# A change to a kernel

A Trainium2 kernel in Tile. Each change is traced through the code before it is run; then its result is given, and at the end why.

## The inputs

The reference program's inputs, by name, type and shape:

~~~text
x: float32 [16, 64, 64, 128]
L0_conv_wf0: float32 [128, 128]
L0_conv_uf0: float32 [128, 128]
L0_conv_bf0: float32 [128]
L0_conv_wf1: float32 [128, 128]
L0_conv_uf1: float32 [128, 128]
L0_conv_bf1: float32 [128]
L0_conv_wi: float32 [128, 128]
L0_conv_ui: float32 [128, 128]
L0_conv_bi: float32 [128]
L0_conv_wo: float32 [128, 128]
L0_conv_uo: float32 [128, 128]
L0_conv_bo: float32 [128]
L0_conv_wc: float32 [128, 128]
L0_conv_uc: float32 [128, 128]
L0_conv_bc: float32 [128]
L1_attn_gamma: float32 [128]
L1_attn_beta: float32 [128]
L1_attn_w_qkv: float32 [128, 384]
L1_attn_w_out: float32 [128, 128]
L1_attn_b_out: float32 [128]
L1_attn_conv_w: float32 [8, 1, 33, 1]
L1_ffn_W: float32 [128, 128]
L1_ffn_V: float32 [128, 128]
L1_ffn_gamma: float32 [128]
L1_ffn_beta: float32 [128]
~~~

## The kernel

This version passes the check below. Parts that the changes do not touch are left out, as marked.

~~~python
from contextlib import ExitStack
import concourse.bass as bass
import concourse.tile as tile
from concourse import bass_isa, mybir
from concourse.masks import make_identity
from concourse._compat import with_exitstack
F32 = mybir.dt.float32
AF = mybir.ActivationFunctionType
ALU = mybir.AluOpType
AX = mybir.AxisListType
PSUM = bass.MemoryType.PSUM
DRAM = bass.MemoryType.DRAM
P = 128
STEPS = 32
HALF = STEPS // 2
AHEAD = 7
PLACE = (0, 2, 1, 3, 2, 0, 3, 1)
EPS = 1e-5
def inv_std(nc, pool, out, var, mhalf, tag):
    p, n = var.shape
    ve = pool.tile([P, n], F32, tag=f"{tag}_ve", name=f"{tag}_ve")
    nc.gpsimd.tensor_scalar(ve[:p], var, EPS, None, ALU.add)
    nc.gpsimd.tensor_tensor(out, ve[:p], mhalf[:p, :n], ALU.pow)
def group_stats(nc, tc, x, ident, mhalf, gmean, grstd, aside):
    B, D0, D1, F = x.shape
    N = D0 * D1
    K = N // P
    GS = 4
    LAST = 2
    with ExitStack() as ctx:
        cp = ctx.enter_context(tc.tile_pool(name="gs_c", bufs=1))
        ld = ctx.enter_context(tc.tile_pool(name="gs_ld", bufs=12))
        sp = ctx.enter_context(tc.tile_pool(name="gs_s", bufs=2))
        ps = ctx.enter_context(tc.tile_pool(name="gs_ps", bufs=4, space=PSUM))
        ps1 = ctx.enter_context(tc.tile_pool(name="gs_ps1", bufs=1, space=PSUM))
        avg = cp.tile([P, P], F32, name="gs_avg")
# ... lines 37 to 44 left out
        def images(b0, b1):
            v = Images()
            v.b0, v.n, v.cols = b0, b1 - b0, slice(b0, b1)
            for name, w in (("mv", 2), ("dev", 1), ("ve", 1)):
                setattr(v, name, cp.tile([P, v.n, w], F32, name=f"gs_{name}{b0}"))
            return v
        def centre(v, copy, eng):
            mg = ps1.tile([P, B], F32, tag="mg", name="gs_mg")[:, : v.n]
            dev = v.dev[:, :, 0]
            nc.tensor.matmul(mg, avg, v.mv[:, :, 0], start=True, stop=True)
            copy(gmean[:, v.cols], mg)
            eng.tensor_tensor(dev, v.mv[:, :, 0], gmean[:, v.cols], ALU.subtract)
            eng.tensor_tensor(dev, dev, dev, ALU.mult)
            eng.tensor_tensor(dev, dev, v.mv[:, :, 1], ALU.add)
        def spread(v, copy):
            vg = ps1.tile([P, B], F32, tag="vg", name="gs_vg")[:, : v.n]
            ve = v.ve[:, :, 0]
            nc.tensor.matmul(vg, avg, v.dev[:, :, 0], start=True, stop=True)
            copy(ve, vg)
            nc.gpsimd.tensor_scalar(ve, ve, EPS, None, ALU.add)
            nc.gpsimd.tensor_tensor(grstd[:, v.cols], ve, mhalf[:, : v.n], ALU.pow)
        first, last = images(0, B - LAST), images(B - LAST, B)
        for b in range(B):
            v = first if b < last.b0 else last
            rows = x[b].rearrange("i j f -> (i j) f").rearrange("(p k) f -> p k f", k=K)
            st = sp.tile([P, K // 4, 6], F32, tag="st", name="gs_st")
            for q in range(K // 4):
                if q % 2 == 0:
                    xb = ld.tile([P, 8, F], F32, tag="xb", name="gs_xb")
                    nc.sync.dma_start(out=xb, in_=rows[:, 4 * q : 4 * q + 8, :])
                tp = ps.tile([P, 4, P], F32, tag="tp", name="gs_tp")
# ... lines 76 to 86 left out
def lstm_tiles(nc, cp, shape, w, u, bias):
    B, D0, F = shape
    S = 2
    HB = B // S
    KT = D0 * HB // P
    wt, ut, bt = [], [], []
    for g in range(5):
        a = cp.tile([P, P], F32, name=f"ls_w{g}")
        nc.scalar.dma_start(out=a, in_=w[g])
        wt.append(a)
        a = cp.tile([P, P], F32, name=f"ls_u{g}")
        nc.scalar.dma_start(out=a, in_=u[g])
        ut.append(a)
        a = cp.tile([P, 1], F32, name=f"ls_b{g}")
        nc.scalar.dma_start(out=a, in_=bias[g].rearrange("(p o) -> p o", o=1))
        bt.append(a)
    hs = [cp.tile([P, S, D0 + 1, HB], F32, name=f"ls_h{k}") for k in range(2)]
    cs = [cp.tile([P, S, D0 + 1, HB], F32, name=f"ls_cell{k}") for k in range(2)]
    for a in (*hs, *cs):
        nc.vector.memset(a, 0.0)
    xs = [cp.tile([P, KT, F], F32, name=f"ls_xt{k}") for k in range(AHEAD + 4)]
    for a in xs:
        nc.gpsimd.memset(a, 0.0)
    rows = [cp.tile([P, KT, 2 * F + 4], F32, name=f"ls_tt{k}") for k in range(7)]
    for a in rows:
        nc.vector.memset(a[:, :, F : F + 4], 1.0)
    moments = [cp.tile([P, KT, 2], F32, name=f"ls_mv{k}") for k in range(len(rows))]
    for a in moments:
        nc.vector.memset(a, 1.0)
    later = cp.tile([P, P // HB], F32, name="ls_later")
# ... lines 117 to 121 left out
def lstm_grid(nc, tc, x, fixed, stats, ident, mhalf, gmean, grstd, t1, acc):
    B, D0, D1, F = x.shape
    S = 2
    HB = B // S
    T = P // HB
    NC = D0 * HB
    KT = NC // P
    xv = x.rearrange("b i j f -> (i j) b f")
    tv = t1.rearrange("b n f -> n b f")
    with ExitStack() as ctx:
# ... lines 132 to 148 left out
            def part(a, first):
                return a[:, s0:s1, first : first + v.n].rearrange("p s c b -> p s (c b)")
# ... lines 151 to 159 left out
        def view(v, a):
            return a[:, v.off : v.off + v.cols].rearrange("p (s x) -> p s x", s=v.ns)
        def span(v, s, i, c):
            n = (v.hi - v.base) * HB
            return slice((s - v.s0) * n + (i - v.base) * HB, (s - v.s0) * n + (i - v.base + c) * HB)
        def inner(v, i, c):
            first = max(i, v.lo)
            r = v.d + (D1 - 1) * first
            return slice((first - i) * HB, c * HB), slice(r, r + (D1 - 1) * (i + c - first - 1) + 1, D1 - 1)
        def norm(v, a):
            return a[:, v.s0 * HB : v.s1 * HB].rearrange("p (s b) -> p s b", b=HB)[:, :, None, :].to_broadcast([P, v.ns, v.n, HB])
        def load(v, eng=nc.sync):
            for k, s, i, c in v.tiles:
                rows, cells = inner(v, i, c)
                eng.dma_start(out=v.xt[rows, k, :], in_=xv[cells, s * HB : s * HB + HB])
        def enter(vs):
            xp = ps_t.tile([P, NC], F32, tag="xp", name="ls_xp")
# ... lines 177 to 183 left out
            for v in vs:
                if v is v.first:
                    v.xn = wk.tile([P, NC], F32, tag="xn", name="ls_xn", bufs=4)
# ... lines 187 to 191 left out
        def add_states(v):
            v.hsum = wk.tile([P, NC], F32, tag="hsum", name="ls_hsum")[:, : v.cols].rearrange("p (s x) -> p s x", s=v.ns)
            nc.vector.tensor_add(v.hsum, v.hu, v.hl)
        def gate_x(v, g):
            v.z[g] = ps_z.tile([P, NC], F32, tag="z", name="ls_z")
            nc.tensor.matmul(v.z[g][:, : v.total], wt[g], v.xn[:, : v.total], start=True, stop=True)
        def gate_h(v, g):
            hin = (v.hu, v.hl)[g] if g < 2 else v.hsum
            z = v.first.z[g][:, v.off : v.off + v.cols]
            nc.tensor.matmul(view(v, v.first.z[g]), ut[g], hin, start=False, stop=True, skip_group_check=True)
            a = wk.tile([P, NC], F32, tag=f"g{g}", name=f"ls_g{g}", bufs=3)
            nc.scalar.activation(a[:, : v.cols], z, AF.Tanh if g == 4 else AF.Sigmoid, bias=bt[g])
            v.a[g] = a[:, : v.cols].rearrange("p (s x) -> p s x", s=v.ns)
        def turn(v):
            hq = ps_t.tile([P, KT, P], F32, tag="hq", name="ls_hq")
            for k, s, i, c in v.tiles:
                q = c * HB
                j = (i - v.base) * HB
                nc.tensor.transpose(hq[:q, k, :], v.rows_of[:, s - v.s0, j : j + q], ident)
            for q, k0, k1 in v.parts:
                nc.vector.tensor_add(v.tt[:q, k0:k1, 0:F], hq[:q, k0:k1, :], v.xt[:q, k0:k1, :])
        def measure(v):
            for k, s, i, c in v.tiles:
                q = c * HB
                st = sm.tile([P, 6], F32, tag="st", name="ls_st")
                nc.vector.bn_stats(st[:q], v.tt[:q, k, 0:F])
                nc.vector.bn_aggr(v.mv[:q, k, :], st[:q])
        def factors(v):
            k = len(v.tiles)
            mean, var = v.mv[:, 0:k, 0], v.mv[:, 0:k, 1]
            ve = sm.tile([P, 2, KT], F32, tag="ve", name="ls_ve")
# ... lines 223 to 233 left out
            v.nb = sm.tile([P, KT], F32, tag="nb", name="ls_nb")
            nc.gpsimd.tensor_scalar(v.tt[:, 0:k, F], mean, -1.0, None, ALU.mult)
            nc.gpsimd.tensor_tensor(v.nb[:, :k], v.tt[:, 0:k, F], v.tt[:, 0:k, F + 3], ALU.mult)
        def normalise(v):
            for k, s, i, c in v.tiles:
                q = c * HB
                nc.scalar.activation(
                    v.tt[:q, k, F + 4 :], v.tt[:q, k, 0:F], AF.Identity, bias=v.nb[:q, k : k + 1],
                    scale=v.tt[:q, k, F + 3 : F + 4],
                )
        def store(v):
            for k, s, i, c in v.tiles:
                rows, cells = inner(v, i, c)
                nc.sync.dma_start(out=tv[cells, s * HB : s * HB + HB], in_=v.tt[rows, k, :])
        def collect(v):
            for q, k0, k1 in v.parts:
                i = v.tiles[k0][2] // T
                a = acc[:q, v.s0 : v.s1, i : i + (k1 - k0) // v.ns, :]
                y = v.tt[:q, k0:k1, F + 4 :].rearrange("p (s t) f -> p s t f", s=v.ns)
                nc.vector.tensor_tensor(a, a, y, ALU.add)
# ... lines 254 to 280 left out
        def get(t):
            return units[t] if 0 <= t < len(units) else None
# ... lines 283 to 322 left out
        ):
            stats([lambda a=a: [load(v, nc.scalar) for v in units[a : min(a + 2, AHEAD)]] for a in range(0, AHEAD, 2)])
            wk = ctx.enter_context(tc.tile_pool(name="ls_wk", bufs=2, reuse_waits="tile"))
            sm = ctx.enter_context(tc.tile_pool(name="ls_sm", bufs=4, reuse_waits="tile"))
            ps_z = ctx.enter_context(tc.tile_pool(name="ls_psz", bufs=6, space=PSUM, reuse_waits="tile"))
            ps_t = ctx.enter_context(tc.tile_pool(name="ls_pst", bufs=1, space=PSUM, reuse_waits="tile"))
# ... lines 329 to 338 left out
def column(nc, pool, vec, name):
    a = pool.tile([P, 1], F32, name=name)
    nc.scalar.dma_start(out=a, in_=vec.rearrange("(p o) -> p o", o=1))
    return a
def head_mask(nc, pool, heads):
    mask = pool.tile([P, heads], F32, name="head_mask")
    nc.gpsimd.memset(mask, 1.0)
    dh = P // heads
    for base, sign in ((0, 1), (dh - 1, -1)):
        nc.gpsimd.affine_select(
            out=mask, in_=mask, compare_op=ALU.is_ge, fill=0.0, base=base,
            pattern=[[-dh * sign, heads]], channel_multiplier=sign,
        )
    return mask
def landmarks(nc, tc, acc, gamma, beta, wqkv, mask, ident, qm, km, pinvT):
    B, M = qm.shape[1], qm.shape[3]
    H = mask.shape[1]
    NP = H // 2
    ITERS = 6
    GI = 8
    NT = NP * B // GI
    FLIP = range(NT * 3 // 8)
    W = GI // 2
    E = P // NP
    halves = [slice(0, M), slice(M, P)]
    with ExitStack() as ctx:
        cp = ctx.enter_context(tc.tile_pool(name="lm_c", bufs=1))
        wk = ctx.enter_context(tc.tile_pool(name="lm_wk", bufs=4))
        ps = ctx.enter_context(tc.tile_pool(name="lm_ps", bufs=8, space=PSUM))
        def bank():
            return ps.tile([P, GI, M], F32, tag="bank", name="lm_bank")
        def wide(n):
            return [ps.tile([P, W, n], F32, tag="bank", name="lm_bank") for _ in range(2)]
        def tiles(name, n=NT):
            return [cp.tile([P, GI, M], F32, name=f"lm_{name}{k}") for k in range(n)]
        gm = cp.tile([P, 1], F32, name="lm_gm")
        nc.vector.tensor_scalar(gm, gamma, 1.0 / M, None, ALU.mult)
        side = cp.tile([P, 2], F32, name="lm_side")
        nc.vector.tensor_reduce(side, mask.rearrange("p (n j) -> p j n", j=2), AX.X, ALU.add)
        qside = cp.tile([P, 2], F32, name="lm_qside")
        nc.vector.tensor_scalar(qside, side, 0.25, None, ALU.mult)
        eye = cp.tile([P, M + 2], F32, name="lm_eye")
# ... lines 381 to 383 left out
        for v in (7.0, 15.0, 13.0):
            t = cp.tile([P, GI, M], F32, name=f"lm_eye{int(v)}")
            nc.vector.tensor_scalar(t, eye[:, None, 0:M].to_broadcast([P, GI, M]), v, None, ALU.mult)
            eyes.append(t)
        kl = cp.tile([P, B, M], F32, name="lm_kl")
        PZ = [cp.tile([P, GI, 2, M], F32, name=f"lm_pz{k}") for k in range(NT)]
        PP, X = ([a[:, :, i] for a in PZ] for i in range(2))
        XT, BD, A = (tiles(n) for n in ("xt", "b", "a"))
        PT = tiles("pt", len(FLIP))
        total = cp.tile([P, NT, GI], F32, name="lm_total")
        recip = cp.tile([P, NT, GI], F32, name="lm_recip")
        colmax = cp.tile([P, NT, 2], F32, name="lm_colmax")
        def images(w):
            return slice(w * GI, (w + 1) * GI)
        xl = [wk.tile([P, GI, M], F32, tag="xl", name="lm_xl") for w in range(B // GI)]
        def project_queries(w):
            q = bank()
            nc.tensor.matmul(q, wqkv[:, 0:P], xl[w], start=True, stop=True)
            for j in range(2):
                nc.scalar.activation(qm[:, images(w), j, :], q, AF.Copy, scale=qside[:, j : j + 1])
        def project_keys(w):
            k = bank()
            nc.tensor.matmul(k, wqkv[:, P : 2 * P], xl[w], start=True, stop=True)
            nc.vector.tensor_copy(kl[:, images(w)], k)
        def part_keys(w):
            for j in range(2):
                nc.gpsimd.tensor_scalar(km[:, images(w), j, :], kl[:, images(w)], side[:, j : j + 1], None, ALU.mult)
        def similarities(w):
            s = [bank() for n in range(NP)]
            for i in range(GI):
                for n in range(NP):
                    rows = slice(n * E, (n + 1) * E)
                    nc.tensor.matmul(
                        s[n][:, i, :], qm[rows, w * GI + i].rearrange("p j m -> p (j m)"), kl[rows, w * GI + i, :],
                        start=True, stop=True,
                    )
            return s
        def exponentials(k, s):
            mx = wk.tile([P, GI], F32, tag="mx", name="lm_mx")
            nc.vector.tensor_reduce(mx, s, AX.X, ALU.max)
            nc.vector.tensor_tensor(X[k], s, mx[:, :, None].to_broadcast([P, GI, M]), ALU.subtract)
            nc.scalar.activation(X[k], X[k], AF.Exp)
        def weights(k):
            nc.vector.tensor_reduce(total[:, k], X[k], AX.X, ALU.add)
            nc.vector.reciprocal(recip[:, k], total[:, k])
            nc.gpsimd.tensor_tensor(X[k], X[k], recip[:, k, :, None].to_broadcast([P, GI, M]), ALU.mult)
        def products(*blocks):
            for m in range(GI):
                for p, lhsT, rhs, across in blocks:
                    out = p[:, m] if not isinstance(p, list) else p[m // W][:, m % W].rearrange("p t m -> p (t m)")
                    for r in range(2):
                        nc.tensor.matmul(
                            out[halves[r ^ across]], lhsT[halves[r], m, :], rhs[halves[r], m], start=True, stop=True
                        )
        def turned(k):
            two = wide(M + 2)
            for m in range(GI):
                for r in halves:
                    nc.tensor.matmul(two[m // W][r, m % W, :], X[k][r, m, :], eye[r, :], start=True, stop=True)
            for i, p in enumerate(two):
                nc.scalar.copy(XT[k][:, i * W : (i + 1) * W], p[:, :, 0:M])
            return two
        def column_sums(k, two):
            for i, p in enumerate(two):
                nc.vector.tensor_reduce(colmax[:, k, i : i + 1], p[:, :, M], AX.X, ALU.max)
        def squares(k):
            sides = range(2 if k in FLIP else 1)
            ps_ = [bank() for i in sides]
            products(*[(ps_[i], XT[k], XT[k], i) for i in sides])
            for i in sides:
                nc.scalar.copy((PP, PT)[i][k], ps_[i])
        with tc.manual_schedule(
            engines={mybir.EngineType.PE, mybir.EngineType.DVE, mybir.EngineType.Activation, mybir.EngineType.Pool}
        ):
            for w in range(B // GI):
                p = ps.tile([P, W, P], F32, tag="bank", name="lm_bank")
# ... lines 460 to 482 left out
            top = cp.tile([P, 2], F32, name="lm_top")
# ... lines 484 to 489 left out
            zs = cp.tile([P, 3], F32, name="lm_zscale")
# ... lines 491 to 494 left out
            def eye_minus(out, i, p, it):
                nc.vector.scalar_tensor_tensor(out, p, zs[:, 1:2] if it == 0 else -1.0, eyes[i], ALU.mult, ALU.add)
            def fourth(out, p, it):
                nc.scalar.activation(out, p, AF.Copy, scale=zs[:, 2:3] if it == 0 else 0.25)
# ... lines 499 to 523 left out
            def give(k):
                w, n = divmod(k, NP)
                eng = (nc.sync, nc.gpsimd)[k % 2]
                eng.dma_start(out=pinvT[images(w), :, n * M : (n + 1) * M].rearrange("b p m -> p b m"), in_=X[k])
            F = list(FLIP)
            D = [k for k in range(NT) if k not in FLIP]
            def straight(op, k, it):
                return [(op, k, it, 0)]
            def flipped(op, k, it):
                return [(op, k, it, 1)]
            def both(k, it):
                return flipped("T", k, it) + straight("PZ", k, it)
            for it in range(ITERS):
# ... lines 537 to 543 left out
                half = [flipped("C", k, it) for k in F] + [flipped("E", k, it) for k in F[:2]]
                ends = [straight("Z" if last else "PZ", k, it) for k in D]
                slots += [a + b for a, b in zip(half, ends)]
                if last:
# ... lines 548 to 559 left out
def conv_lines(nc, pool, conv_w, dram):
    H, _, KS, _ = conv_w.shape
    T = 32
    W = T + KS - 1
    flat = dram.tile([H, T + W], F32, name="cb_flat")
    line = pool.tile([H, T + W], F32, name="cb_line")
# ... lines 566 to 568 left out
    tm = pool.tile([T, H, W], F32, name="cb_tm")
    nc.scalar.dma_start(out=tm, in_=bass.AP(tensor=flat.tensor, offset=flat.offset, ap=[[1, T], [T + W, H], [1, W]]))
    turn = pool.tile([T, T], F32, name="cb_turn")
# ... lines 572 to 576 left out
def conv_bands(nc, ps, tm, turn, bands):
    W, HH = tm.shape[2], bands.shape[1]
    t = ps.tile([P, HH, turn.shape[1]], F32, tag="t", name="cb_t")
    for h in range(tm.shape[1]):
        r = h // HH * W
        nc.tensor.matmul(t[r : r + W, h % HH, :], tm[:, h, :], turn, start=True, stop=True)
    nc.scalar.copy(bands, t)
def attention_tiles(nc, cp, sp, ps, dram, shape, values, conv_w, w_out, b_out, ffn_w, ident):
    N, F = shape
    H = conv_w.shape[0]
    M = P // 2
    DH = F // H
    C = 4
    NP = H // 2
    W2 = 2 * DH
    BF = mybir.dt.bfloat16
    tm, turn = conv_lines(nc, sp, conv_w, dram)
    bands = cp.tile([P, H // 2, W2], F32, name="bands")
    wo = cp.tile([P, F], F32, name="at_wo")
# ... lines 596 to 598 left out
    B = values.shape[0]
    none = sp.tile([DH, F], F32, name="at_none")
# ... lines 601 to 606 left out
    bo = cp.tile([P, F], F32, name="at_bo")
    nc.scalar.dma_start(out=bo, in_=b_out.rearrange("(o f) -> o f", o=1).to_broadcast([P, F]))
    wf = cp.tile([P, P], F32, name="at_wf")
    nc.scalar.dma_start(out=wf, in_=ffn_w)
    wfT = cp.tile([P, P], F32, name="at_wfT")
    ones = cp.tile([P, W2], F32, name="at_ones")
    nc.vector.memset(ones, 1.0)
    ones_b = cp.tile([P, P], BF, name="at_onesb")
    nc.vector.memset(ones_b, 1.0)
    split = cp.tile([P, NP, W2], F32, name="at_split")
    nc.vector.memset(split, 0.0)
    tops, gs = [], []
    for k in range(2):
        a = cp.tile([P, NP, W2, C], BF, name=f"at_top{k}")
        nc.vector.memset(a, 0.0)
        tops.append(a)
        a = cp.tile([P, NP, 2, DH], F32, name=f"at_g{k}")
# ... lines 624 to 626 left out
    pairs = cp.tile([P, 2, 6], F32, name="at_pairs")
    nc.gpsimd.tensor_tensor(pairs, quarters[:, 0:2], quarters[:, 2:4], ALU.add)
    six = cp.tile([P, 3, 2], F32, name="at_six")
    nc.gpsimd.tensor_tensor(six.rearrange("p k j -> p (k j)"), pairs[:, 0], pairs[:, 1], ALU.add)
    nth = cp.tile([P, 2], F32, name="at_nth")
    nc.gpsimd.tensor_tensor(nth, six[:, 0], six[:, 1], ALU.add)
    nc.gpsimd.tensor_tensor(nth, nth, six[:, 2], ALU.add)
    minus = cp.tile([P, 2, M], BF, name="at_minus")
    ident_b = cp.tile([P, P], BF, name="at_identb")
    def turn_weights():
        t = ps.tile([P, 2, P], F32, tag="t", name="fx_t")
        nc.tensor.transpose(t[:, 0, :], wf, ident)
        nc.scalar.copy(wfT, t[:, 0, :])
        nc.scalar.copy(ident_b, ident)
        nc.scalar.mul(minus, nth[:, :, None].to_broadcast([P, 2, M]), -1.0)
    jobs = [lambda: conv_bands(nc, ps, tm, turn, bands), turn_weights]
    return (bands, wo, bo, wfT, ones, ones_b, minus, ident_b, split, tops, gs), jobs
def load_rows(nc, pool, t1, b, g):
    F, GC = P, 4 * P
    a = pool.tile([P, GC // P, F], F32, tag="xh", name="at_xh", bufs=3)
    nc.sync.dma_start(out=a, in_=t1[b, g * GC : (g + 1) * GC, F + 4 :].rearrange("(k p) f -> p k f", p=P))
    return a
def attention(nc, tc, t1, gamma, beta, wqkv, ident, mhalf, fixed, xp, rows, qm, km, pinvT, vd, t2, wx, wx_stats, out):
    B, N, _ = t1.shape
    F = P
    M = km.shape[3]
    H = fixed[0].shape[1] * 2
    DH = F // H
    K = N // P
    C = 4
    Q = K // C
    NP = H // 2
    W2 = 2 * DH
    GC = C * P
    BF = mybir.dt.bfloat16
    with ExitStack() as ctx:
        big = ctx.enter_context(tc.tile_pool(name="at_big", bufs=2, reuse_waits="tile"))
        wk = ctx.enter_context(tc.tile_pool(name="at_wk", bufs=1, reuse_waits="tile"))
        sm = ctx.enter_context(tc.tile_pool(name="at_sm", bufs=2, reuse_waits="tile"))
        ps = ctx.enter_context(tc.tile_pool(name="at_ps", bufs=1, space=PSUM, reuse_waits="tile"))
        def bank(k, shape, dtype=F32):
            return ps.tile(shape, dtype, tag=f"bank{k}", name=f"at_bank{k}")
        def banks(*ks):
            return [bank(k, [P, GC]) for k in ks]
        def pair():
            return ps.tile([P, 2, GC], F32, tag="pair", name="at_pair")
        bands, wo, bo, wfT, ones, ones_b, minus, ident_b, split, tops, gs = fixed
        W = 2 * W2
        NB = GC // W2
        def quarter(n):
            return slice(n * W2, (n + 1) * W2)
        def half(j):
            return slice(j * M, (j + 1) * M)
# ... lines 680 to 683 left out
        def prepare(b):
            im = Image()
            im.b = b
            im.groups = []
            for g in range(Q):
                gr = Group()
                gr.im, gr.g = im, g
                gr.cols = slice(g * GC, (g + 1) * GC)
                im.groups.append(gr)
            return im
        def projected(im):
            im.qm = qm[:, im.b].rearrange("p j m -> p (j m)")
            im.mxq = sm.tile([P, NP, Q], F32, tag="mxq", name="at_mxq")
        def attended(im):
            im.km = km[:, im.b].rearrange("p j m -> p (j m)")
            im.PB = wk.tile([P, NP, M], F32, tag="pb", name="at_pb")
            nc.sync.dma_start(out=im.PB.rearrange("p n m -> p (n m)"), in_=pinvT[im.b])
        def load(gr):
            gr.xh = load_rows(nc, xp, t1, gr.im.b, gr.g)
        def load_sum(gr):
            gr.T = wk.tile([P, C, F + 4], F32, tag="T", name="at_T", bufs=4)
            nc.sync.dma_start(out=gr.T, in_=t1[gr.im.b, gr.cols, 0 : F + 4].rearrange("(k p) f -> p k f", p=P))
        def load_values(gr):
            gr.win = wk.tile([P, NB, F // 2], F32, tag="win", name="at_win", bufs=3)
            rows = vd[gr.im.b]
            for r in range(2):
                nc.sync.dma_start(
                    out=gr.win[half(r)],
                    in_=bass.AP(
                        tensor=rows.tensor, offset=rows.offset + gr.g * GC * F + r * (F // 2),
                        ap=[[F, W], [W2 * F, NB], [1, F // 2]],
                    ),
                )
        def carry_factors(gr):
            gr.nbt = nb = sm.tile([P, 2, C], F32, tag="nb", name="at_nb")
            nc.gpsimd.tensor_tensor(nb[:, 1], gr.T[:, :, F], gr.T[:, :, F + 2], ALU.mult)
            nc.gpsimd.tensor_scalar(nb[:, 0], gr.T[:, :, F + 2], 1.0, None, ALU.add)
        def carry(gr, c, eng):
            x, scale, bias = gr.T[:, c, 0:F], gr.nbt[:, 0, c : c + 1], gr.nbt[:, 1, c : c + 1]
            if eng is nc.scalar:
                nc.scalar.activation(x, x, AF.Identity, bias=bias, scale=scale)
            else:
                eng.tensor_scalar(x, x, scale, bias, ALU.mult, ALU.add)
        def carry_bias(gr):
            x = gr.T[:, :, 0:F]
            nc.gpsimd.tensor_tensor(x, x, bo[:, None, :].to_broadcast([P, C, F]), ALU.add)
        def turn(a, k):
            p = bank(k, [P, C, P])
            for c in range(C):
                nc.tensor.transpose(p[:, c, :], a[:, c, :], ident)
            return p.rearrange("p c n -> p (c n)")
        def turn_rows(gr):
            gr.px = turn(gr.xh, 0)
        def keep_rows(gr):
            gr.xT = wk.tile([P, GC], F32, tag="xT", name="at_xT")
            nc.scalar.activation(gr.xT, gr.px, AF.Identity, bias=beta, scale=gamma)
        def turn_output(gr):
            gr.pz = turn(gr.z, 1)
        def keep_output(gr):
            gr.zT = wk.tile([P, GC], F32, tag="zT", name="at_zT")
            nc.scalar.copy(gr.zT, gr.pz)
        def project_keys(gr):
            (gr.pk,) = banks(0)
            nc.tensor.matmul(gr.pk, wqkv[:, P : 2 * P], gr.xT, start=True, stop=True)
        def keep_keys(gr):
            gr.KT = big.tile([P, GC], F32, tag="KT", name="at_KT", bufs=Q + 1)
            nc.scalar.copy(gr.KT, gr.pk)
        def project_values(gr):
            (gr.pv,) = banks(1)
            for c in range(C):
                cs = slice(c * P, (c + 1) * P)
                nc.tensor.matmul(gr.pv[:, cs], gr.xT[:, cs], wqkv[:, 2 * P : 3 * P], start=True, stop=True)
        def keep_projected(gr):
            gr.V = big.tile([P, C, F], F32, tag="V", name="at_v", bufs=Q + 1)
            nc.scalar.copy(gr.V.rearrange("p c f -> p (c f)"), gr.pv)
            rows = vd[gr.im.b, DH + gr.g * GC : DH + (gr.g + 1) * GC, :]
            nc.sync.dma_start(out=rows.rearrange("(k p) f -> p k f", p=P), in_=gr.V)
        def project_queries(gr):
            (gr.pq,) = banks(5)
            nc.tensor.matmul(gr.pq, wqkv[:, 0:P], gr.xT, start=True, stop=True)
        def keep_queries(gr):
            gr.QT = big.tile([P, GC], F32, tag="QT", name="at_QT", bufs=2 * Q + 1)
            nc.scalar.mul(gr.QT, gr.pq, 0.25)
        def turn_split(im):
            r = bank(3, [P, P])
            nc.tensor.transpose(r, split.rearrange("p n s -> p (n s)"), ident)
            im.minus = wk.tile([P, P], BF, tag="minus", name="at_minus3")
            nc.scalar.copy(im.minus, r)
        def spread_values(im):
            g = bank(2, [P, NP, DH])
            for n in range(NP):
                for j in range(2):
                    nc.tensor.matmul(g[half(j), n], im.PB[half(j), n, :], im.AV[half(j), n], start=True, stop=True)
            im.G = gs[im.b % 2]
            nc.scalar.copy(im.G[:, :, 0, :], g)
        def greatest(gr):
            gr.s = banks(0, 1, 2, 3)
            for n in range(NP):
                nc.tensor.matmul(gr.s[n], gr.im.qm[quarter(n)], gr.KT[quarter(n)], start=True, stop=True)
        def keep_greatest(gr):
            for n in (3, 2, 1, 0):
                nc.vector.tensor_reduce(gr.im.mxq[:, n : n + 1, gr.g], gr.s[n], AX.X, ALU.max)
        def shift(im):
            mx = sm.tile([P, NP], F32, tag="mx", name="at_mx")
            nc.vector.tensor_reduce(mx, im.mxq, AX.X, ALU.max)
            part = sm.tile([P, NP], BF, tag="part", name="at_part")
            nc.gpsimd.tensor_scalar(part, mx, -1.0, None, ALU.mult)
            nc.gpsimd.tensor_copy(split[:, :, 0], part)
            nc.gpsimd.tensor_tensor(mx, mx, split[:, :, 0], ALU.add)
            part = sm.tile([P, NP], BF, tag="part", name="at_part")
            nc.gpsimd.tensor_scalar(part, mx, -1.0, None, ALU.mult)
            nc.gpsimd.tensor_copy(split[:, :, 1], part)
            nc.gpsimd.tensor_tensor(mx, mx, split[:, :, 1], ALU.add)
            nc.gpsimd.tensor_scalar(split[:, :, 2], mx, -1.0, None, ALU.mult)
        def sums(im):
            im.sums = sm.tile([P, P], F32, tag="sums", name="at_sums")
            im.total = wk.tile([P, NP, P], F32, tag="total", name="at_total", bufs=2)
        def weigh(gr):
            both = pair()
            s = (*banks(4, 5), both[:, 0], both[:, 1])
            im = gr.im
            for n in range(NP):
                nc.tensor.matmul(
                    s[n].rearrange("p (c m) -> p c m", c=C), ones_b[n * W2 : n * W2 + 3, :],
                    im.minus[n * W2 : n * W2 + 3, None, :].to_broadcast([3, C, P]), start=True, stop=False,
                )
            for c in range(C):
                for n in range(NP):
                    nc.tensor.matmul(
                        s[n][:, c * P : (c + 1) * P], gr.KT[quarter(n), c * P : (c + 1) * P],
                        im.qm[quarter(n)], start=False, stop=(c == C - 1),
                    )
            gr.s = s
        def weights(gr):
            gr.e = wk.tile([P, NP, C, P], F32, tag="e", name="at_e")
            for n in range(NP):
                nc.scalar.activation(gr.e[:, n].rearrange("p c m -> p (c m)"), gr.s[n], AF.Exp)
        def attend_values(gr, p):
            p = p[:, 0, 0:P]
            for c in range(C):
                for n in range(NP):
                    nc.tensor.matmul(
                        p[quarter(n)], gr.V[:, c, quarter(n)], gr.e[:, n, c, :],
                        start=(c == 0), stop=(c == C - 1), skip_group_check=True,
                    )
            gr.p = p
        def keep_values(gr):
            im, p = gr.im, gr.p
            if gr.g == 0:
                nc.vector.tensor_copy(im.sums, p)
            else:
                nc.vector.tensor_tensor(im.sums, p, im.sums, ALU.add)
        def add_weights(gr, cs, start=False):
            e, total = gr.e, gr.im.total
            if start:
                nc.gpsimd.tensor_tensor(total, e[:, :, cs[0], :], e[:, :, cs[1], :], ALU.add)
                cs = cs[2:]
            for c in cs:
                nc.gpsimd.tensor_tensor(total, total, e[:, :, c, :], ALU.add)
        def convolve(gr, p):
            at = p.rearrange("p k x -> p (k x)")[:, GC // 2 : GC // 2 * 3].rearrange("p (j x) -> p j x", j=2)
            for h in range(H):
                r, i = divmod(h, H // 2)
                nc.tensor.matmul(
                    at[quarter(PLACE[h]), h % 2], bands[half(r), i, :], gr.win[half(r), :, i * DH : (i + 1) * DH],
                    start=True, stop=True, skip_group_check=True,
                )
            gr.cv = at.rearrange("p j (k d) -> p j k d", d=DH)
        def gather(im):
            at = bank(2, [P, C, P])
            nc.tensor.transpose(at[:, 0, :], im.sums, ident)
            for n in range(NP):
                nc.tensor.matmul(at[:, 1, W2 * n : W2 * n + 2], im.total[:, n, :], ones[:, 0:2], start=True, stop=True)
            im.AV = sm.tile([P, NP, DH], F32, tag="av", name="at_av")
            rs = sm.tile([P, NP], F32, tag="rs", name="at_rs")
            nc.vector.reciprocal(rs, at[:, 1, :].rearrange("p (n c) -> p n c", n=NP)[:, :, 0])
            for j in range(2):
                rows = half(j)
                nc.vector.tensor_tensor(
                    im.AV[rows], at[rows, 0, :].rearrange("p (n j d) -> p n j d", n=NP, j=2)[:, :, j, :],
                    rs[rows, :, None].to_broadcast([M, NP, DH]), ALU.mult,
                )
        def compare(gr):
            gr.both = pair()
            gr.s = (*banks(4, 5), gr.both[:, 0], gr.both[:, 1])
            for c in range(C):
                for n in range(NP):
                    nc.tensor.matmul(
                        gr.s[n][:, c * P : (c + 1) * P], gr.QT[quarter(n), c * P : (c + 1) * P],
                        gr.im.km[quarter(n)], start=True, stop=True,
                    )
        def topmost(gr):
            gr.mx = sm.tile([P, NP, C, 2], F32, tag="cmx", name="at_cmx")
            for s, n, k in ((gr.s[1], 1, 1), (gr.both.rearrange("p n x -> p (n x)"), 2, 2), (gr.s[0], 0, 1)):
                nc.vector.tensor_reduce(
                    gr.mx[:, n : n + k].rearrange("p n c j -> p (n c j)"), s.rearrange("p (x m) -> p x m", m=M), AX.X, ALU.max
                )
        def part_top(gr):
            gr.top = top = tops[gr.g % 2]
            mx = gr.mx.rearrange("p n c j -> p n j c")
            nc.gpsimd.tensor_copy(top[:, :, 0:2], mx)
            nc.gpsimd.tensor_tensor(mx, mx, top[:, :, 0:2], ALU.subtract)
            nc.gpsimd.tensor_copy(top[:, :, 2:4], mx)
            nc.gpsimd.tensor_tensor(top[:, :, 4:6], mx, top[:, :, 2:4], ALU.subtract)
        def turn_top(gr):
            gr.pt = bank(2, [P, C, P], BF)
            for c in range(C):
                nc.tensor.transpose(gr.pt[:, c, :], gr.top[:, :, :, c].rearrange("p n s -> p (n s)"), ident_b)
        def keep_top(gr):
            gr.tT = wk.tile([P, GC], BF, tag="topT", name="at_topT")
            nc.scalar.copy(gr.tT, gr.pt.rearrange("p c n -> p (c n)"))
        def soften(gr):
            gr.s = banks(0, 1, 2, 3)
            m2 = minus.rearrange("p j m -> p (j m)")
            for n in range(NP):
                nc.tensor.matmul(gr.s[n], m2[quarter(n)], gr.tT[quarter(n)], start=True, stop=False)
            for n in range(NP):
                nc.tensor.matmul(gr.s[n], gr.im.km[quarter(n)], gr.QT[quarter(n)], start=False, stop=True)
        def softened(gr):
            gr.eT = wk.tile([P, NP, GC], F32, tag="eT", name="at_eT")
            for n in range(NP):
                nc.scalar.activation(gr.eT[:, n], gr.s[n], AF.Exp)
        def attend(gr):
            gr.o = banks(4, 5)
            for h in range(H):
                n, j = divmod(h, 2)
                nc.tensor.matmul(
                    gr.o[j][quarter(PLACE[h])], gr.im.G[half(j), n].rearrange("p t d -> p (t d)"), gr.eT[half(j), n, :],
                    start=True, stop=True,
                )
        def divide(gr):
            t = wk.tile([P, 2, NB, 2, DH], F32, tag="t", name="at_t")
            for j in (1, 0):
                nc.vector.transpose(t[:, j].rearrange("p k t d -> p (k t d)"), gr.o[j])
            r = sm.tile([P, 2, NB], F32, tag="r", name="at_r")
            nc.vector.reciprocal(r, t[:, :, :, 1, 0])
            gr.m = wk.tile([P, NB, 2, DH], F32, tag="m", name="at_m")
            nc.vector.tensor_tensor(
                gr.m.rearrange("p k j d -> p j k d"), t[:, :, :, 0, :], r[:, :, :, None].to_broadcast([P, 2, NB, DH]), ALU.mult
            )
        def add_convolved(gr):
            m = gr.m.rearrange("p k j d -> p j k d")
            nc.vector.tensor_tensor(m, gr.cv, m, ALU.add)
        def turn_attended(gr):
            gr.oT = wk.tile([P, GC], F32, tag="oT", name="at_oT")
            nc.vector.transpose(gr.oT, gr.m.rearrange("p k j d -> p (k j d)"))
        def output(gr):
            gr.po = bank(3, [P, C, F])
            for c in range(C):
                nc.tensor.matmul(gr.po[:, c, :], gr.oT[:, c * P : (c + 1) * P], wo, start=True, stop=True)
        def keep_sum(gr):
            gr.u = wk.tile([P, C, F], F32, tag="u", name="at_u", bufs=2)
            nc.vector.tensor_tensor(gr.u, gr.po, gr.T[:, :, 0:F], ALU.add)
            for a in (t2, out):
                nc.sync.dma_start(out=a[gr.im.b, gr.cols, :].rearrange("(k p) f -> p k f", p=P), in_=gr.u)
        def measure(gr):
            gr.mu = sm.tile([P, C, 2], F32, tag="mu", name="at_mu")
            for c in range(C):
                st = sm.tile([P, 6], F32, tag="st", name="at_st")
                nc.vector.bn_stats(st, gr.u[:, c, :])
                nc.vector.bn_aggr(gr.mu[:, c, :], st)
        def factors(gr):
            gr.r3 = r3 = sm.tile([P, C], F32, tag="r3", name="at_r3")
            inv_std(nc, sm, r3, gr.mu[:, :, 1], mhalf, "at3")
            gr.nb = nb = sm.tile([P, C], F32, tag="nb3", name="at_nb3")
            nc.gpsimd.tensor_tensor(nb, gr.mu[:, :, 0], r3, ALU.mult)
            nc.gpsimd.tensor_scalar(nb, nb, -1.0, None, ALU.mult)
        def normalise(gr):
            gr.z = wk.tile([P, C, F], F32, tag="z", name="at_z")
            for c in range(C):
                nc.scalar.activation(
                    gr.z[:, c, :], gr.u[:, c, :], AF.Identity, bias=gr.nb[:, c : c + 1], scale=gr.r3[:, c : c + 1]
                )
        def feed(gr):
            (gr.pf,) = banks(3)
            nc.tensor.matmul(gr.pf, wfT, gr.zT, start=True, stop=True)
        def keep_feed(gr):
            gr.fx = fx = wk.tile([P, GC], F32, tag="fx", name="at_fx")
            nc.scalar.copy(fx.rearrange("p (l c) -> p c l", l=STEPS), gr.pf.rearrange("p (c l) -> p c l", l=STEPS))
            nc.sync.dma_start(out=wx[gr.im.b, :, :, gr.g, :], in_=fx.rearrange("p (h x) -> p h x", h=2))
        def measure_feed(gr):
            nc.vector.bn_stats(wx_stats[:, gr.im.b * Q + gr.g, :], gr.fx)
        images = {b: prepare(b) for b in range(B)}
        def group(s):
            b, g = divmod(s, Q)
            return images[b].groups[g] if b in images else None
        def step(s):
            b, q = divmod(s, Q)
            new, after, mid, was = group(s), group(s + 1), group(s - Q), group(s - Q - 1)
            first, cur, third, fourth = (group(s - 2 * Q + d) for d in (1, 0, -1, -2))
            start = q == 0
            if first:
                compare(first)
            if cur:
                softened(cur)
            if fourth:
                measure(fourth)
            if new:
                project_keys(new)
            if was:
                add_weights(was, (2,))
            if start and mid:
                sums(mid.im)
            if new:
                project_values(new)
# ... lines 989 to 996 left out
            if start and was:
                gather(was.im)
            if start and mid:
                turn_split(mid.im)
            if new:
                keep_queries(new)
# ... lines 1003 to 1006 left out
            if fourth:
                normalise(fourth)
            if mid:
                weigh(mid)
            if new:
                keep_greatest(new)
            if first:
                part_top(first)
            if third:
                output(third)
            if mid:
                weights(mid)
            if first:
                carry(first, 3, nc.gpsimd)
# ... lines 1021 to 1028 left out
            if third:
                keep_sum(third)
            if cur:
                attend(cur)
            if fourth:
                keep_output(fourth)
            if mid:
                add_weights(mid, (3, 1, 0), mid.g == 0)
            both = pair() if cur or mid else None
            if cur:
                convolve(cur, both)
                divide(cur)
            if first:
                carry(first, 0, nc.scalar)
# ... lines 1043 to 1050 left out
            if after:
                keep_rows(after)
            if cur:
                add_convolved(cur)
            if mid:
                attend_values(mid, both)
                keep_values(mid)
            if first:
                soften(first)
                carry(first, 1, nc.scalar)
                carry_bias(first)
            if cur:
                turn_attended(cur)
            if fourth:
                measure_feed(fourth)
# ... lines 1066 to 1084 left out
def recurrence(nc, tc, wx, wx_stats, t2, ffn_v, gamma, beta, ident, mhalf, out):
    B, H = wx.shape[:2]
    N = t2.shape[1]
    L = STEPS
    CH = N // L
    C = 16
    G = CH // C
    S = 4
    NB = L // S
    GI = 2
    LANES = 4
    PARTS = 8
    WARM = 12
    AGREE = 2.0 ** -18
    NG = B // GI
    ALL = WARM + L
    APART = 9
    with ExitStack() as ctx:
        cp = ctx.enter_context(tc.tile_pool(name="rc_c", bufs=1))
        vT = cp.tile([P, P], F32, name="rc_vT")
        scale = cp.tile([P, 1], F32, name="rc_scale")
        shift = cp.tile([P, 1], F32, name="rc_shift")
        res = cp.tile([P, NG], F32, name="rc_res")
        with ExitStack() as fast:
            wp = fast.enter_context(tc.tile_pool(name="rc_wp", bufs=1))
            yp_ = fast.enter_context(tc.tile_pool(name="rc_yp", bufs=1))
            tp = fast.enter_context(tc.tile_pool(name="rc_tp", bufs=8))
            ps_z = fast.enter_context(tc.tile_pool(name="rc_psz", bufs=4, space=PSUM))
            ps_t = fast.enter_context(tc.tile_pool(name="rc_pst", bufs=4, space=PSUM))
            v = cp.tile([P, P], F32, name="rc_v")
            nc.sync.dma_start(out=v, in_=ffn_v)
            vp = ps_t.tile([P, 4, P], F32, tag="t", name="rc_t")
            nc.tensor.transpose(vp[:, 0, :], v, ident)
            nc.vector.tensor_copy(vT, vp[:, 0, :])
            mv = cp.tile([P, 2], F32, name="rc_mv")
# ... lines 1120 to 1126 left out
            def place(g):
                gr = Group()
                gr.g = g
                gr.images = slice(g * GI, (g + 1) * GI)
                gr.w, gr.ys = {}, {}
                gr.last = None
                return gr
            def load(gr, n):
                h, n = 1 - n // (PARTS // 2), n % (PARTS // 2)
                if n == 0:
                    gr.w[h] = wp.tile([P, GI, G, HALF, C], F32, tag=f"w{h}", name=f"rc_w{h}", bufs=(3, 5)[h])
                i, k = divmod(n, PARTS // 2 // GI)
                g = slice(k * G // 2, (k + 1) * G // 2)
                nc.sync.dma_start(
                    out=gr.w[h][:, i, g].rearrange("p g l c -> p (g l c)"),
                    in_=wx[gr.g * GI + i, :, h, g, :].rearrange("p g x -> p (g x)"),
                )
            def turn(gr, s):
                k, r = divmod(s, S)
                if r == 0:
                    gr.tt = tp.tile([P, GI, S, H], F32, tag="tt", name="rc_tt")
                yp = ps_t.tile([P, GI, 2, P], F32, tag="t", name="rc_t")
                for i in range(GI):
                    for j in range(2):
                        nc.tensor.transpose(yp[:, i, j, :], gr.ys[s + j][:, i, :], ident)
                nc.scalar.copy(gr.tt[:, :, r : r + 2, :], yp)
                if r == S - 2:
                    rows = out[gr.images].rearrange("b (c l) f -> c b l f", l=L)[:, :, k * S : (k + 1) * S, :]
                    nc.gpsimd.dma_start(out=rows, in_=gr.tt, accum_op=ALU.add)
            def product(gr):
                gr.z = None
                if gr.last is not None:
                    gr.z = ps_z.tile([P, GI, CH], F32, tag="z", name="rc_z")
                    nc.tensor.matmul(gr.z, vT, gr.last, start=True, stop=True)
            def state(gr, n):
                s = (n - WARM) % L
                w = gr.w[s // HALF][:, :, :, s % HALF, :]
                y = yp_.tile([P, GI, CH], F32, tag="y", name="rc_y", bufs=24)
# ... lines 1165 to 1172 left out
                if n == WARM - 1:
                    gr.last = gr.y0 = yp_.tile([P, GI, CH], F32, tag="y0", name="rc_y0", bufs=LANES)
# ... lines 1175 to 1179 left out
            def check(gr):
                d = yp_.tile([P, GI, CH - 1], F32, tag="d", name="rc_d")
                nc.vector.tensor_sub(d, gr.y0[:, :, 1:CH], gr.last[:, :, 0 : CH - 1])
                nc.vector.tensor_reduce(res[:, gr.g : gr.g + 1], d, AX.XY, ALU.max, apply_absolute_value=True)
            starts = [APART * (g % LANES) + (ALL + 1) * (g // LANES) for g in range(NG)]
            due = {(g, n): max(starts[g] - (10 if n < PARTS // 2 else 4) + n, 0) for g in range(NG) for n in range(PARTS)}
# ... lines 1186 to 1206 left out
        worst = cp.tile([P, 1], F32, name="rc_worst")
        nc.vector.tensor_reduce(worst, res, AX.X, ALU.max)
        nc.gpsimd.partition_all_reduce(worst, worst, P, bass_isa.ReduceOp.max)
        flag = cp.tile([P, 1], mybir.dt.int32, name="rc_flag")
# ... lines 1211 to 1214 left out
def in_order(nc, tc, wx, t2, vT, scale, shift, ident, out):
    B, H = wx.shape[:2]
    N = t2.shape[1]
    SB = 512 // B
    GC = wx.shape[4]
    wv = wx.rearrange("b p h g x -> p b h (g x)")
    with ExitStack() as ctx:
        cp = ctx.enter_context(tc.tile_pool(name="io_c", bufs=1))
        ld = ctx.enter_context(tc.tile_pool(name="io_ld", bufs=1))
        wk = ctx.enter_context(tc.tile_pool(name="io_wk", bufs=1))
        ps_z = ctx.enter_context(tc.tile_pool(name="io_psz", bufs=4, space=PSUM))
        ps_t = ctx.enter_context(tc.tile_pool(name="io_pst", bufs=2, space=PSUM))
        state = cp.tile([P, B], F32, name="io_state")
        nc.vector.memset(state, 0.0)
        with tc.For_i(0, N // 2, GC) as n0:
            wt = ld.tile([P, 2, B, HALF, 2 * GC // STEPS], F32, tag="wt", name="io_wt")
# ... lines 1231 to 1234 left out
            for k in range(2 * GC // P):
                tt = ld.tile([P, B, H], F32, tag="tt", name="io_tt")
                nc.gpsimd.dma_start(out=tt, in_=t2[:, bass.ds(n0 * 2 + k * P, P), :].rearrange("b t f -> t b f"))
                ws = wk.tile([P, P, B], F32, tag="ws", name="io_ws")
# ... lines 1239 to 1245 left out
                ys = wk.tile([P, P, B], F32, tag="ys", name="io_ys")
                last = state
                for s in range(0, P, SB):
                    z = ps_z.tile([P, SB, B], F32, tag="z", name="io_z")
# ... lines 1250 to 1255 left out
                for b in range(0, B, 4):
                    yp = ps_t.tile([P, 4, P], F32, tag="t", name="io_t")
# ... lines 1258 to 1261 left out
GATES = ("f0", "f1", "i", "o", "c")
_INS = (
# ... lines 1264 to 1268 left out
_OUTS = [((16, 64, 64, 128), "float32")]
@with_exitstack
def kernel_body(ctx: ExitStack, tc: tile.TileContext, ins: dict, out: bass.AP):
# ... lines 1272 to 1274 left out
    N = D0 * D1
    HEADS = ins["L1_attn_conv_w"].shape[0]
    const = ctx.enter_context(tc.tile_pool(name="const", bufs=1))
    dram = ctx.enter_context(tc.tile_pool(name="scratch", bufs=1, space=DRAM))
    ident = const.tile([P, P], F32, name="ident")
    make_identity(nc, ident)
    mhalf = const.tile([P, 32], F32, name="mhalf")
    nc.gpsimd.memset(mhalf, -0.5)
    mask = head_mask(nc, const, HEADS)
    wqkv = const.tile([P, 3 * P], F32, name="wqkv")
# ... lines 1285 to 1288 left out
    t1 = dram.tile([B, N, 2 * F + 4], F32, name="t1")
    t2 = dram.tile([B, N, F], F32, name="t2")
    wx = dram.tile([B, P, 2, N // 512, 256], F32, name="wx")
    pinvT = dram.tile([B, P, HEADS // 2 * D0], F32, name="pinvT")
    vd = dram.tile([B, N + F // HEADS * 2, F], F32, name="vd")
    wx_stats = const.tile([P, B * N // 512, 6], F32, name="wx_stats")
    with tc.tile_pool(name="at_c", bufs=1) as ac, tc.tile_pool(name="at_x", bufs=1) as xp, tc.tile_pool(
        name="lmk", bufs=1
    ) as lmk:
        qm = lmk.tile([P, B, 2, D0], F32, name="qm")
        km = lmk.tile([P, B, 2, D0], F32, name="km")
        with tc.tile_pool(name="first", bufs=1) as first:
            acc = first.tile([P, 2, D0 * B // 2 // P, F], F32, name="acc")
            gmean = first.tile([P, B], F32, name="gmean")
            grstd = first.tile([P, B], F32, name="grstd")
            lw = [[ins[f"L0_conv_{k}{g}"] for g in GATES] for k in "wub"]
            with tc.tile_pool(name="ls_c", bufs=1) as lc:
                start = ExitStack()
                cs = start.enter_context(tc.tile_pool(name="cb_s", bufs=1))
                cps = start.enter_context(tc.tile_pool(name="cb_ps", bufs=2, space=PSUM))
# ... lines 1309 to 1314 left out
                def stats(loads):
                    with start:
                        group_stats(nc, tc, x, ident, mhalf, gmean, grstd, jobs[:1] + loads + jobs[1:])
# ... lines 1318 to 1327 left out
def kernel(**inputs):
# ... lines 1329 to 1333 left out
    for name in _INS:
        a = _np.ascontiguousarray(inputs[name])
        arrays[f"in_{name}_dram"] = a
        args[name] = nc.dram_tensor(f"in_{name}_dram", a.shape, mybir.dt.from_np(a.dtype), kind="ExternalInput").ap()
    outs = [
        nc.dram_tensor(f"out_{i}_dram", shape, mybir.dt.from_np(_np.dtype(dtype)), kind="ExternalOutput").ap()
# ... lines 1340 to 1346 left out
~~~

## The check

Each version is built for the chip and then run in the instruction-level simulator with its race detector on. The run must end, and the outputs must be finite and agree with the reference within bounds. A version can fail by a data race, a semaphore race, a deadlock, NaN or inf, wrong values, a read of memory that it has not written, or a refusal by the build. The simulator fills memory that was never written with NaN and refuses most reads of bytes that still belong to an earlier tile. Tile gives a tile its slot at its first write; tiles of one tag take their slots in the order in which the code first writes them, while other ready work may be reordered; a deadlock over slots is found when the kernel is built.

## Change 1, to the kernel above

~~~diff
--- before.py
+++ after.py
@@ -668,8 +668,6 @@
             return ps.tile(shape, dtype, tag=f"bank{k}", name=f"at_bank{k}")
         def banks(*ks):
             return [bank(k, [P, GC]) for k in ks]
-        def pair():
-            return ps.tile([P, 2, GC], F32, tag="pair", name="at_pair")
         bands, wo, bo, wfT, ones, ones_b, minus, ident_b, split, tops, gs = fixed
         W = 2 * W2
         NB = GC // W2
@@ -799,8 +797,7 @@
             im.sums = sm.tile([P, P], F32, tag="sums", name="at_sums")
             im.total = wk.tile([P, NP, P], F32, tag="total", name="at_total", bufs=2)
         def weigh(gr):
-            both = pair()
-            s = (*banks(4, 5), both[:, 0], both[:, 1])
+            s = banks(4, 5, 6, 7)
             im = gr.im
             for n in range(NP):
                 nc.tensor.matmul(
@@ -818,8 +815,8 @@
             gr.e = wk.tile([P, NP, C, P], F32, tag="e", name="at_e")
             for n in range(NP):
                 nc.scalar.activation(gr.e[:, n].rearrange("p c m -> p (c m)"), gr.s[n], AF.Exp)
-        def attend_values(gr, p):
-            p = p[:, 0, 0:P]
+        def attend_values(gr):
+            p = bank(6, [P, P])
             for c in range(C):
                 for n in range(NP):
                     nc.tensor.matmul(
@@ -840,8 +837,8 @@
                 cs = cs[2:]
             for c in cs:
                 nc.gpsimd.tensor_tensor(total, total, e[:, :, c, :], ALU.add)
-        def convolve(gr, p):
-            at = p.rearrange("p k x -> p (k x)")[:, GC // 2 : GC // 2 * 3].rearrange("p (j x) -> p j x", j=2)
+        def convolve(gr):
+            at = bank(7, [P, 2, GC // 2])
             for h in range(H):
                 r, i = divmod(h, H // 2)
                 nc.tensor.matmul(
@@ -864,8 +861,7 @@
                     rs[rows, :, None].to_broadcast([M, NP, DH]), ALU.mult,
                 )
         def compare(gr):
-            gr.both = pair()
-            gr.s = (*banks(4, 5), gr.both[:, 0], gr.both[:, 1])
+            gr.s = banks(4, 5, 6, 7)
             for c in range(C):
                 for n in range(NP):
                     nc.tensor.matmul(
@@ -874,9 +870,9 @@
                     )
         def topmost(gr):
             gr.mx = sm.tile([P, NP, C, 2], F32, tag="cmx", name="at_cmx")
-            for s, n, k in ((gr.s[1], 1, 1), (gr.both.rearrange("p n x -> p (n x)"), 2, 2), (gr.s[0], 0, 1)):
+            for n in (1, 2, 3, 0):
                 nc.vector.tensor_reduce(
-                    gr.mx[:, n : n + k].rearrange("p n c j -> p (n c j)"), s.rearrange("p (x m) -> p x m", m=M), AX.X, ALU.max
+                    gr.mx[:, n].rearrange("p c j -> p (c j)"), gr.s[n].rearrange("p (x m) -> p x m", m=M), AX.X, ALU.max
                 )
         def part_top(gr):
             gr.top = top = tops[gr.g % 2]
@@ -1034,9 +1030,8 @@
                 keep_output(fourth)
             if mid:
                 add_weights(mid, (3, 1, 0), mid.g == 0)
-            both = pair() if cur or mid else None
             if cur:
-                convolve(cur, both)
+                convolve(cur)
                 divide(cur)
             if first:
                 carry(first, 0, nc.scalar)
@@ -1053,7 +1048,7 @@
             if cur:
                 add_convolved(cur)
             if mid:
-                attend_values(mid, both)
+                attend_values(mid)
                 keep_values(mid)
             if first:
                 soften(first)
~~~

### Trace

1. The diff, hunk by hunk.
- Hunk 1 removes `pair()`, the tag "pair" of shape [P, 2, GC] in the PSUM pool `at_ps`.
- `weigh` takes `banks(4, 5, 6, 7)`, with new tags bank6 and bank7.
- `attend_values` allocates `bank(6, [P, P])` in place of `p[:, 0, 0:P]`.
- `convolve` allocates `bank(7, [P, 2, GC // 2])` in place of columns 256 to 767 of the pair.
- `compare` takes `banks(4, 5, 6, 7)` and drops `gr.both`.
- `topmost` issues four reduces, n = 1, 2, 3, 0, in place of three.
- `step` drops `both` and calls `convolve(cur)`.
- `step` calls `attend_values(mid)`.

2. Constants. The output is (16, 64, 64, 128), so B = 16, N = 4096, F = 128, K = 32, C = 4, Q = 8, GC = 512, M = 64. PLACE has 8 entries, so H = 8, DH = 16, NP = 4, W2 = 32, W = 64, NB = 16. `quarter(n)` spans 32 partitions and `half(j)` spans 64.

3. PSUM space. The pool has `bufs=1`. Before: bank0 to bank5 at one bank each and "pair" at 4096 bytes, 8 banks. After: bank0 to bank7, each at most [P, 512] fp32 = 2048 bytes; [P, 2, 256] fp32 is also 2048 bytes. The total is 8 × 2048 = 16384 bytes per partition, the same as before.

4. Removed names. `gr.both` was read in `topmost`, which is rewritten. The printed uses of `both` and `pair` in `attention` are all in the diff. Part of `step` is left out; the verdict does not rest on those lines.

5. `weigh` and `compare`. `both[:, 0]` and `both[:, 1]` were each one [P, 512] bank; `s[2]` and `s[3]` are now tiles of that shape, each in its own bank. In `compare` and `weigh`, the matmul for n reads operands at `quarter(n)`, so four row tiles write four different banks, as required. In `weigh` the `start=True` matmul covers all 512 columns before the `start=False` ones add. Every column that `weights` reads is written.

6. `topmost`. `gr.mx` is [P, 4, 4, 2]; `gr.mx[:, n]` flattens to [P, 8]. `gr.s[n]` viewed as `p (x m)` with m = 64 gives [P, 8, 64], reduced to [P, 8]. Column c·128 + j·64 + m gives x = 2c + j, which matches `(c j)`. The old middle reduce gave 16 values for n = 2 and 3 together; now n = 2 and n = 3 give 8 each. All four n are written, with one PSUM input per VectorE instruction.

7. `attend_values`. `p` is [P, 128] in bank6. For c = 0, n = 0..3, `start=True` writes `p[quarter(n)]`, one quadrant each. The operands span all 128 partitions, so these are column tiles, not row tiles. c = 1..3 accumulate and `keep_values` reads the full tile right after. The bank now holds nothing else live.

8. Slots of bank6 and bank7 in one step, in printed order: `compare(first)`, whose readers are `topmost` (call left out, but `part_top(first)` needs its result and the pair had the same single slot); `weigh(mid)`, read by `weights(mid)`; `convolve(cur)` on bank7, read by `add_convolved(cur)`; `attend_values(mid)` on bank6, read by `keep_values(mid)`. Each tile's readers are issued before the next tile of its tag is first written. The old pair slot chained the same users and held both banks together, so the new waits are a subset. No slot cycle appears on first, middle or last steps.

9. `convolve`, old layout. The flat pair has 1024 columns; the slice 256:768 split with j = 2 gives j = 0 at columns 256 to 511 and j = 1 at columns 512 to 767. So j = 0 lay in the first bank and j = 1 in the second. In the new layout j = 0 is columns 0 to 255 and j = 1 is columns 256 to 511 of the single bank7.

10. The loop by hand, with `r, i = divmod(h, 4)`, operands `bands[half(r), i, :]` and `gr.win[half(r), ...]`, output `at[quarter(PLACE[h]), h % 2]`:
- h = 0: rows 0–63, quadrant 0, j = 0.
- h = 1: rows 0–63, quadrant 2, j = 1.
- h = 2: rows 0–63, quadrant 1, j = 0.
- h = 3: rows 0–63, quadrant 3, j = 1.
- h = 4: rows 64–127, quadrant 2, j = 0.
- h = 5: rows 64–127, quadrant 0, j = 1.
- h = 6: rows 64–127, quadrant 3, j = 0.
- h = 7: rows 64–127, quadrant 1, j = 1.

11. Did the old layout keep row tiles apart? In bank j = 0 the quadrants were 0, 1 for r = 0 and 2, 3 for r = 1. In bank j = 1 they were 2, 3 for r = 0 and 0, 1 for r = 1. Each bank × quadrant had exactly one writer. PLACE and the slice across the bank boundary together produce that separation.

12. Does the new layout? With one bank, quadrant 0 is written by h = 0 (row tile 0) and h = 5 (row tile 64); quadrant 2 by h = 1 and h = 4; quadrant 1 by h = 2 and h = 7; quadrant 3 by h = 3 and h = 6. Each pair is two different row tiles into one bank × quadrant, at disjoint columns of 256. The Trainium skill, "PSUM — Partial Sum Buffer", states that two TensorE writes from different row tiles of one tiling mode into one bank × quadrant collide, and that software must synchronise them. The Trainium skill, "TensorE: Matmul & The Clock Gate", states that matmuls in distinct row groups run concurrently, starting a few nanoseconds apart, though they start and end in program order.

13. Is there a line that orders them? The eight matmuls are issued back to back with no other-engine dependency among them. They write disjoint bytes of one tile. Two TensorE instructions get queue order only from Tile, which does not cover row tiles in one bank; the remedy there is separate tiles, and this change merges them into one. h = 3 and h = 6 are three instructions apart, h = 1 and h = 4 likewise, and nothing makes the later wait for the earlier's completion. The suspicion stands.

14. Values apart from the collision. Every matmul has `start=True, stop=True`, so a later one clears bits, not data, and nothing accumulates. The eight writes cover four quadrants × two halves, so `gr.cv` as `p j (k d)` = [P, 2, 16, 16] is fully written before `add_convolved`. No NaN or unwritten read arises.

15. Weighing. Space, shapes, slot order and coverage all close. The one open fault is the bank × quadrant shared by two row tiles in `convolve`, first met at the first step with `cur` set (s = 16). A refusal at build time is conceivable, but no printed line shows such a check, and a pass remains possible if the detector overlooks matmul against matmul. The forecast is a PSUM bank conflict reported as a data race.

Verdict before the run: it fails with a data race (chance of passing: 27 in 100).

### Result

The version failed with a data race.

~~~text
PsumBankConflict: PSUM bank conflict (core 0): PE WRITE(at_bank7_20344) and the earlier PE WRITE(at_bank7_20344) both use PSUM bank 7, partitions 64-95, and nothing orders them: the earlier instruction is PE instruction #7180 and engine PE is only synchronized with PE instructions through #7162. PSUM collision: two Tensor Engine matmuls from different row tiles (stationary operands at SBUF partitions 0 and 64, tiling mode 64x32) write the same PSUM bank quadrant (partitions 64-95 and 64-95) without ordering. The PE array runs different row tiles of one tiling mode concurrently; on trn2 this is NRT error 1004 (PSUM_COLLISION) at 4 or more fp32 columns per matmul and silently wrong sums at 1-2 columns.
Prior Instruction I-20346 :  PE Matmult out=[dt.float32@at_bank7_20344_set+33024:[[512, 32], [1, 256]]] in=[dt.float32@at_win_20039_set+16:[[1024, 64], [64, 16], [1, 16]], dt.float32@bands_125_set+32:[[128, 64], [1, 32]]] start_tensor_calc=True stop_tensor_calc=True tile_size=(64, 32) tile_position=(0, 64) 
Current Instruction I-20349 :  PE Matmult wait:S[DMAHW4_49]>=2768 out=[dt.float32@at_bank7_20344_set+32768:[[512, 32], [1, 256]]] in=[dt.float32@at_win_20039_set+65536:[[1024, 64], [64, 16], [1, 16]], dt.float32@bands_125_set+8192:[[128, 64], [1, 32]]] start_tensor_calc=True stop_tensor_calc=True tile_size=(64, 32) tile_position=(64, 64) 
~~~

## Trying a fix

Steps 12 and 13 found it: I-20346, tile_position (0, 64), is h = 1 and I-20349, at (64, 64), is h = 4, both on partitions 64-95 of bank 7. `PLACE` must give each quadrant's two halves to one row tile, keeping the single bank.

~~~diff
--- before.py
+++ after.py
@@ -15,5 +15,5 @@
 HALF = STEPS // 2
 AHEAD = 7
-PLACE = (0, 2, 1, 3, 2, 0, 3, 1)
+PLACE = (0, 0, 1, 1, 2, 2, 3, 3)
 EPS = 1e-5
 def inv_std(nc, pool, out, var, mhalf, tag):
~~~

Heads 0 to 3 now fill both halves of quadrants 0 and 1 from row tile 0, and heads 4 to 7 those of 2 and 3 from row tile 64. `attend` still covers four quadrants in each bank, each bank having one row tile, and its layout still matches `gr.cv`. The risk is `wo`: its left-out lines likely place rows by `PLACE`; a fixed order there would give wrong values. PSUM space is unchanged, so a pass is the likelier outcome. Chance of passing: 85 in 100.

The patched version passed the check.

The run confirms that the new `PLACE` cures the fault in the simulator: one row tile per quadrant of bank 7. The patched version was not run on a chip. The change stays whole. The `wo` remark guessed at left-out lines; the pass bears it out. Giving `convolve` two banks could also serve.

## Why change 1 failed

The rule, in the message and in the Trainium skill, "PSUM — Partial Sum Buffer": unordered writes from different row tiles of one tiling mode into one bank × quadrant collide; at 256 columns, error 1004 is to be expected on a chip (not run). Before, `GC // 2 : GC // 2 * 3` straddled two banks, which together with the old `PLACE` protected the loop. In the patched version, different quadrants of bank 7 still serve two row tiles; the vendor guide quoted there says that different row tiles cannot access one bank at the same time, and a simulator pass does not settle that for the chip.

The trace in hindsight. Step 12 decided it, naming the reported pair. The wait that I-20349 carries, `wait:S[DMAHW4_49]>=2768`, is for a DMA and orders nothing against I-20346. Step 13 has one false phrase. "Separate tiles, and this change merges them into one" is false: the old output was already one tile, `pair()`, of two banks; the banks were merged. Steps 4 and 8 could not see the left-out lines of `step`, the `topmost` call among them. The result settles the doubts of step 15: the build accepted the kernel, and the detector checks matmul against matmul. The patched version's pass shows that the check sees no second fault behind this one.

To carry over. When a change moves matmul outputs in PSUM or changes the partitions of their operands, list for each matmul its operands' partitions, its bank and its output quadrants. Check that no bank × quadrant gets unordered writes from two row tiles of one tiling mode, even at disjoint columns.
